# A change to a kernel

A Trainium2 kernel in Tile for eight cores. Each change is traced through the code before it is run; then its result is given, and at the end why.

## The inputs

From the reference program:

~~~python
kernel_name = 'mk_metaformer_d2_conv_nchw128_f904db'
~~~

The reference program's inputs, by name, type and shape, before any split over the cores:

~~~text
x: bfloat16 [32, 128, 32, 32]
L0_conv_gamma: bfloat16 [128]
L0_conv_beta: bfloat16 [128]
L0_conv_w_in: bfloat16 [256, 128]
L0_conv_b_in: bfloat16 [256]
L0_conv_w_ih: bfloat16 [512, 256]
L0_conv_b_ih: bfloat16 [512]
L0_conv_w_hh: bfloat16 [512, 512]
L0_conv_b_hh: bfloat16 [512]
L0_conv_w_out: bfloat16 [128, 512]
L0_conv_b_out: bfloat16 [128]
L0_ffn_router_w: bfloat16 [128, 8]
L0_ffn_router_b: bfloat16 [8]
L0_ffn_expert_w: bfloat16 [8, 128, 128]
L0_ffn_expert_b: bfloat16 [8, 128]
L1_conv_kernel: bfloat16 [128, 9, 1, 128]
L1_conv_bias: bfloat16 [128]
L1_ffn_W: bfloat16 [128, 128]
L1_ffn_V: bfloat16 [128, 128]
L1_ffn_gamma: bfloat16 [128]
L1_ffn_beta: bfloat16 [128]
~~~

## The kernel

This version passes the check below.

~~~python
from contextlib import ExitStack
import concourse.bass as bass
from concourse import mybir
from concourse.libnrt import PhysicalAddress, get_dma_mask_from_physical, logical_to_physical_core_id
from concourse.masks import make_identity
F32, F16, BF = mybir.dt.float32, mybir.dt.float16, mybir.dt.bfloat16
I32 = mybir.dt.int32
AF = mybir.ActivationFunctionType
ALU = mybir.AluOpType
AX = mybir.AxisListType
PSUM = bass.MemoryType.PSUM
GROUPS = [list(range(8))]
WARM = 28
WARM1 = 6
WARM_PE = 36
LATE = range(4, 8)
L, NC_ = 64, 64
TOL = 2.0 ** -7
SM = dict(gamma=0, beta=1, b_in=2, b_ih=4, b_hh=8, b_out=12, cb=13, g1=14, b1=15)
def input_shard_spec():
    return {"x": (("core_a", "core_b", "hbm"), None, None, None)}
def kernel(tc, ins, outs):
    nc = tc.nc
    mm, act, dve, pool = nc.tensor.matmul, nc.scalar.activation, nc.vector, nc.gpsimd
    out = outs[0]
    with tc.tile_pool(name="keep", bufs=1) as kp, tc.tile_pool(name="wk", bufs=2) as wk, \
            tc.tile_pool(name="pr", bufs=2, space=PSUM) as pr, tc.tile_pool(name="pw", bufs=4, space=PSUM) as pw:
        rnn_scope = ExitStack()
        rn = rnn_scope.enter_context(tc.tile_pool(name="rnn", bufs=1))
        dr = rnn_scope.enter_context(tc.tile_pool(name="dr", bufs=3, space=bass.MemoryType.DRAM))
        pre_scope = ExitStack()
        pre = pre_scope.enter_context(tc.tile_pool(name="pre", bufs=1))
        wide = [False, 0]
        def ps(long=False):
            if wide[0]:
                if long:
                    return pr.tile([128, 512], F32, name="accA")
                wide[1] += 1
                if wide[1] % 3 == 0:
                    return pr.tile([128, 512], F32, name="accB")
            return pw.tile([128, 512], F32, name="w")
        x_sb = kp.tile([128, 4096], BF, name="x_sb")
        for i in range(4):
            (nc.sync, nc.scalar)[i % 2].dma_start(out=x_sb[:, i * 1024:(i + 1) * 1024], in_=ins["x"][i].rearrange("c h w -> c (h w)"))
        idf = kp.tile([128, 128], F32, name="idf")
        make_identity(nc, idf[:])
        win_r = pre.tile([128, 2, 128], BF, name="win_r")
        nc.sync.dma_start(out=win_r[:], in_=ins["L0_conv_w_in"].rearrange("(m p) k -> p m k", p=128))
        wih_r = pre.tile([128, 4, 256], BF, name="wih_r")
        nc.scalar.dma_start(out=wih_r[:], in_=ins["L0_conv_w_ih"].rearrange("(m p) k -> p m k", p=128))
        wbig = pre.tile([128, 4, 512], BF, name="wbig")
        nc.sync.dma_start(out=wbig[:], in_=ins["L0_conv_w_hh"].rearrange("(m p) k -> p m k", p=128))
        smb = kp.tile([128, 16], BF, name="smb")
        for n_, (key, name, n) in enumerate((
                ("gamma", "L0_conv_gamma", 1), ("beta", "L0_conv_beta", 1), ("b_in", "L0_conv_b_in", 2),
                ("b_ih", "L0_conv_b_ih", 4), ("b_hh", "L0_conv_b_hh", 4), ("b_out", "L0_conv_b_out", 1),
                ("cb", "L1_conv_bias", 1), ("g1", "L1_ffn_gamma", 1), ("b1", "L1_ffn_beta", 1))):
            nc.sync.dma_start(out=smb[:, SM[key]:SM[key] + n], in_=ins[name].rearrange("(j p) -> p j", p=128))
        wout_r = kp.tile([128, 512], BF, name="wout_r")
        nc.sync.dma_start(out=wout_r[:], in_=ins["L0_conv_w_out"][:, :])
        rw = kp.tile([128, 8], BF, name="rw")
        nc.sync.dma_start(out=rw[:], in_=ins["L0_ffn_router_w"][:, :])
        rb1 = kp.tile([1, 8], BF, name="rb1")
        nc.sync.dma_start(out=rb1[:], in_=ins["L0_ffn_router_b"].rearrange("(o e) -> o e", o=1))
        ew = kp.tile([128, 8, 128], BF, name="ew")
        nc.sync.dma_start(out=ew[:], in_=ins["L0_ffn_expert_w"].rearrange("e d c -> d e c"))
        eb = kp.tile([128, 128], BF, name="eb")
        pool.memset(eb[:], 0.0)
        nc.sync.dma_start(out=eb[8:16, :], in_=ins["L0_ffn_expert_b"][:, :])
        ck = kp.tile([128, 9, 128], BF, name="ck")
        nc.sync.dma_start(out=ck[:], in_=ins["L1_conv_kernel"].rearrange("c k o d -> c (k o) d"))
        w1r = kp.tile([128, 128], BF, name="w1r")
        nc.sync.dma_start(out=w1r[:], in_=ins["L1_ffn_W"][:, :])
        v1r = kp.tile([128, 128], BF, name="v1r")
        nc.sync.dma_start(out=v1r[:], in_=ins["L1_ffn_V"][:, :])
        tch = kp.tile([128, 1], F32, name="tch")
        dve.memset(tch[:], 1.0)
        act(tch[:], tch[:], AF.Sqrt)
        one = kp.tile([128, 128], BF, name="one")
        dve.memset(one[:], 1.0)
        onef = kp.tile([128, 1], F32, name="onef")
        dve.memset(onef[:], 1.0)
        avg = kp.tile([128, 1], BF, name="avg")
        dve.memset(avg[:], 1.0 / 128)
        eps6 = kp.tile([128, 1], F32, name="eps6")
        dve.memset(eps6[:], 1e-6)
        nh = kp.tile([128, 32], F32, name="nh")
        dve.memset(nh[:], -0.5)
        idb = kp.tile([128, 128], BF, name="idb")
        idh = kp.tile([128, 128], F16, name="idh")
        cen = kp.tile([128, 128], BF, name="cen")
        dve.tensor_scalar(out=cen[:], in0=idf[:], scalar1=1.0 / 128, scalar2=None, op0=ALU.subtract)
        cenf = kp.tile([128, 128], F32, name="cenf")
        dve.tensor_scalar(out=cenf[:], in0=idf[:], scalar1=1.0 / 128, scalar2=None, op0=ALU.subtract)
        dve.tensor_copy(idb[:], idf[:])
        dve.tensor_copy(idh[:], idf[:])
        rbp = kp.tile([128, 4, 8], F32, name="rbp")
        for e in range(8):
            pool.memset(rbp[:, :, e:e + 1], -1e-6 * e)
        xg = rn.tile([128, 64, 4, 66], F16, name="xg")
        pool.memset(xg[:, :, :, 0:2], 0.0)
        gt = [kp.tile([128, 512], F16, name=f"gt{i}") for i in range(4)]
        for i in range(4):
            pool.memset(gt[i][:], 0.0)
        def center(xs, n, stat_rhs=None):
            pc = ps()
            mm(pc[:, 0:n], lhsT=cen[:], rhs=xs, start=True, stop=True)
            xc = wk.tile([128, 512], F16, name="xc", bufs=4)
            act(xc[:, 0:n], pc[:, 0:n], AF.Copy)
            yield 1
            sq = wk.tile([128, 512], BF, name="sq")
            act(sq[:, 0:n], pc[:, 0:n], AF.Square)
            yield 1
            pl = ps()
            plv = pl[:, 0:64].rearrange("p (j e) -> p j e", j=4)
            for j in range(n // 128):
                if stat_rhs is not None:
                    mm(plv[:, j, 0:8], lhsT=xc[:, j * 128:(j + 1) * 128], rhs=stat_rhs, start=True, stop=True)
                mm(plv[:, j, 8:9], lhsT=sq[:, j * 128:(j + 1) * 128], rhs=avg[:], start=True, stop=True)
            return xc, plv
        def rstd(plv, n, eps, dt):
            v = wk.tile([128, 4], F32, name="v4", bufs=4)
            j = n // 128
            act(v[:, 0:j], plv[:, 0:j, 8], AF.Copy, bias=eps)
            r = wk.tile([128, 4], dt, name="r4" + ("h" if dt == F16 else "f"), bufs=4)
            pool.tensor_tensor(out=r[:, 0:j], in0=v[:, 0:j], in1=nh[:, 0:j], op=ALU.pow)
            return r
        def spread(r, n=512, pr_=None):
            if pr_ is None:
                pr_ = ps()
            for j in range(n // 128):
                mm(pr_[:, j * 128:(j + 1) * 128], lhsT=r[:, j:j + 1].broadcast_to([128, 128]), rhs=idh[:], start=True, stop=True)
            return pr_
        ln0 = rn.tile([128, 64, 64], F16, name="ln0")
        sq0 = pre.tile([128, 8, 512], BF, name="sq0")
        r0 = kp.tile([128, 32], F16, name="r0")
        s0 = kp.tile([128, 32], F32, name="s0")
        bsum = kp.tile([128, 2, 8], F32, name="bsum")
        whh = kp.tile([128, 4, 512], BF, name="whh")
        wih = kp.tile([128, 2, 512], BF, name="wih")
        wou = kp.tile([128, 4, 128], BF, name="wou")
        win = kp.tile([128, 256], F32, name="win")
        wv1 = kp.tile([128, 2, 128], BF, name="wv1")
        w1T, v1T = wv1[:, 0, :], wv1[:, 1, :]
        pl0 = [pr.tile([128, 16], F32, name="accA"), pr.tile([128, 16], F32, name="accB")]
        dm = pr.tile([128, 128], F32, name="accB")
        def warm(k):
            for _ in range(k):
                mm(dm[:], lhsT=one[:], rhs=one[:], start=True, stop=True)
        def win_transpose():
            p = ps()
            for m in range(2):
                mm(p[:, m * 128:(m + 1) * 128], lhsT=win_r[:, m, :], rhs=idb[:], start=True, stop=True)
            dve.tensor_copy(win[:], p[:, 0:256])
        def transpose(w, k):
            p = ps()
            for m in range(4):
                mm(p[:, m * 128:(m + 1) * 128], lhsT=w[:, m, k * 128:(k + 1) * 128], rhs=idb[:], start=True, stop=True)
            return p
        def sqrts(h):
            sl = slice(16 * h, 16 * h + 16)
            act(s0[:, sl], pl0[h][:], AF.Sqrt, bias=eps6[:])
            with nc.allow_low_precision("fp16 is enough for a scale"):
                dve.reciprocal(out=r0[:, sl], in_=s0[:, sl])
        def variance(j):
            pc = ps()
            mm(pc[:], lhsT=cen[:], rhs=x_sb[:, j * 512:(j + 1) * 512], start=True, stop=True)
            act(sq0[:, j], pc[:], AF.Square)
        def varsum(j):
            for i in range(4):
                c = 4 * (j % 4) + i
                mm(pl0[j // 4][:, c:c + 1], lhsT=sq0[:, j, i * 128:(i + 1) * 128], rhs=avg[:], start=True, stop=True)
        def scale(j):
            pr_ = spread(r0[:, 4 * j:4 * j + 4])
            dve.scalar_tensor_tensor(out=ln0[:, :, 8 * j:8 * (j + 1)].rearrange("c p k -> c k p"),
                                     in0=pr_[:].rearrange("c (k p) -> c k p", p=64), scalar=1.0,
                                     in1=x_sb[:, j * 512:(j + 1) * 512].rearrange("c (k p) -> c k p", p=64),
                                     op0=ALU.mult, op1=ALU.mult, accum_out=bsum[:, 0, j:j + 1])
        def square(j):
            pc = ps()
            mm(pc[:], lhsT=cen[:], rhs=ln0[:, :, 8 * j:8 * j + 8], start=True, stop=True)
            jq = wk.tile([128, 512], BF, name="jk")
            act(jq[:], pc[:], AF.Square, accum_out=bsum[:, 1, j:j + 1])
        ENG = {mybir.EngineType.PE, mybir.EngineType.Activation, mybir.EngineType.DVE}
        order = ExitStack()
        order.enter_context(tc.manual_schedule(engines=ENG))
        warm(24)
        variance(0)
        variance(1)
        for j in range(2, 8):
            varsum(j - 2)
            variance(j)
            if j == 5:
                win_transpose()
                sqrts(0)
            warm(4)
        scale(0)
        scale(1)
        varsum(6)
        varsum(7)
        sqrts(1)
        for j in range(2, 8):
            scale(j)
            square(j - 2)
        square(6)
        square(7)
        psm = ps()
        mm(psm[:, 0:8], lhsT=cenf[:], rhs=bsum[:, 0, :], start=True, stop=True)
        part0 = kp.tile([128, 2], F32, name="part0")
        dve.tensor_reduce(out=part0[:, 0:1], in_=psm[:, 0:8], axis=AX.X, op=ALU.add)
        dve.tensor_reduce(out=part0[:, 1:2], in_=bsum[:, 1, :], axis=AX.X, op=ALU.add)
        sm = kp.tile([128, 16], F32, name="sm")
        dve.tensor_copy(sm[:], smb[:])
        bg = kp.tile([128, 4], F32, name="bg")
        dve.tensor_tensor(out=bg[:], in0=sm[:, 4:8], in1=sm[:, 8:12], op=ALU.add)
        for k in range(2):
            act(wih[:, k, :], transpose(wih_r, k)[:], AF.Copy)
        for k in range(2):
            act(whh[:, k, :], transpose(wbig, k)[:], AF.Copy)
        pw2 = transpose(wbig, 2)
        warm(24)
        act(tch[:], tch[:], AF.Tanh)
        def allreduce(part, tag, k=2):
            every = kp.tile([128, 8, k], F32, name="every" + tag)
            tot = kp.tile([128, k], F32, name="tot" + tag)
            with tc.collective(replica_groups=GROUPS, shared_outs=[every[:]], sems=1) as cc:
                (recv,) = cc.sems
                inc = cc.remote_dma_broadcast_einops(every[:], part[:], remote_sem=recv, repeat="R p f -> S p R f")
                cc.wait_inc(recv, inc, acquire=[every[:]])
            dve.tensor_reduce(out=tot[:], in_=every[:].rearrange("p r f -> p f r"), axis=AX.X, op=ALU.add)
            return tot
        def bn_affine(s1, s2, g, b, tag, now=None):
            mv = kp.tile([128, 6], F32, name="mv" + tag)
            n = 1.0 / 32768
            dve.scalar_tensor_tensor(out=mv[:, 2:3], in0=s1, scalar=n * n, in1=s1, op0=ALU.mult, op1=ALU.mult)
            dve.scalar_tensor_tensor(out=mv[:, 2:3], in0=s2, scalar=n, in1=mv[:, 2:3], op0=ALU.mult, op1=ALU.subtract)
            dve.tensor_scalar(out=mv[:, 2:3], in0=mv[:, 2:3], scalar1=0.0, scalar2=1e-5, op0=ALU.max, op1=ALU.add)
            pool.tensor_tensor(out=mv[:, 1:2], in0=mv[:, 2:3], in1=nh[:, 0:1], op=ALU.pow)
            if now:
                now(mv[:, 1:2])
            dve.tensor_scalar(out=mv[:, 4:5], in0=s1, scalar1=-n, scalar2=None, op0=ALU.mult)
            dve.tensor_tensor(out=mv[:, 3:4], in0=mv[:, 1:2], in1=g, op=ALU.mult)
            dve.scalar_tensor_tensor(out=mv[:, 5:6], in0=mv[:, 4:5], scalar=mv[:, 3:4], in1=b, op0=ALU.mult, op1=ALU.add)
            return mv[:, 3:4], mv[:, 5:6]
        wg = kp.tile([128, 256], F32, name="wg")
        dve.tensor_scalar(out=wg[:], in0=win[:], scalar1=sm[:, 0:1], scalar2=None, op0=ALU.mult)
        tot0 = allreduce(part0, "0")
        wa = kp.tile([128, 256], F16, name="wa")
        wz = kp.tile([128, 256], F16, name="wz")
        def weights0(r):
            dve.tensor_copy(whh[:, 2, :], pw2[:])
            dve.tensor_scalar(out=wa[:], in0=wg[:], scalar1=r, scalar2=None, op0=ALU.mult)
            pz0 = ps()
            mm(pz0[:, 0:256], lhsT=cen[:], rhs=wa[:], start=True, stop=True)
            act(wz[:, 0:128], pz0[:, 0:128], AF.Copy)
            act(wz[:, 128:256], pz0[:, 128:256], AF.Copy)
        a0, c0 = bn_affine(tot0[:, 0:1], tot0[:, 1:2], sm[:, 0:1], sm[:, 1:2], "0", weights0)
        pb = ps()
        for m in range(2):
            mm(pb[:, m:m + 1], lhsT=win[:, m * 128:(m + 1) * 128], rhs=c0, start=True, stop=True)
        bz = kp.tile([128, 2], F32, name="bz")
        dve.tensor_tensor(out=bz[:], in0=pb[:, 0:2], in1=sm[:, 2:4], op=ALU.add)
        dve.tensor_copy(whh[:, 3, :], transpose(wbig, 3)[:])
        def misc():
            p = ps()
            for k in range(4):
                mm(p[:, k * 128:(k + 1) * 128], lhsT=wout_r[:, k * 128:(k + 1) * 128], rhs=idb[:], start=True, stop=True)
            dve.tensor_copy(wou[:].rearrange("p a b -> p (a b)"), p[:])
            yield 1
            p = ps()
            mm(p[:, 256:384], lhsT=w1r[:], rhs=idb[:], start=True, stop=True)
            mm(p[:, 384:512], lhsT=v1r[:], rhs=idb[:], start=True, stop=True)
            dve.tensor_copy(wv1[:].rearrange("p a b -> p (a b)"), p[:, 256:512])
            yield 1
            prb = ps()
            mm(prb[:, 0:8], lhsT=one[0:1, :], rhs=rb1[:], start=True, stop=True)
            dve.tensor_tensor(out=rbp[:], in0=rbp[:], in1=prb[:, None, 0:8].broadcast_to([128, 4, 8]), op=ALU.add)
            yield 1
            pvv = ps()
            mm(pvv[:, 0:128], lhsT=v1r[:], rhs=v1r[:], start=True, stop=True)
            vab = wk.tile([128, 128], F32, name="vab")
            vrs = kp.tile([128, 1], F32, name="vrs")
            act(vab[:], pvv[:, 0:128], AF.Abs, accum_out=vrs[:])
            dve.tensor_scalar(out=bad[:, 0:1], in0=vrs[:], scalar1=1.21, scalar2=None, op0=ALU.is_gt)
        flg = kp.tile([1, 1], I32, name="flg")
        bad = kp.tile([128, 2], F32, name="bad")
        order.close()
        pre_scope.close()
        rn2 = rnn_scope.enter_context(tc.tile_pool(name="rnn2", bufs=1, reuse_waits="tile"))
        HA = rn2.tile([128, L, 2, NC_], F16, name="HA")
        HB = rn2.tile([128, L, 2, NC_], F16, name="HB")
        t2 = kp.tile([128, L, NC_], F16, name="t2")
        ln = kp.tile([128, L, NC_], F16, name="ln")
        order = ExitStack()
        order.enter_context(tc.manual_schedule(engines=ENG))
        hwA = [kp.tile([128, 2, NC_], F16, name=f"hwA{i}") for i in range(2)]
        hwB = [kp.tile([128, 2, NC_], F16, name=f"hwB{i}") for i in range(2)]
        def gates(p0, np_):
            n = 64 * np_
            inp = wk.tile([128, 2, 512], F16, name="inp")
            for m in range(2):
                pz = ps()
                mm(pz[:, 0:n], lhsT=wz[:, m * 128:(m + 1) * 128], rhs=ln0[:, p0:p0 + np_, :], start=True, stop=True)
                th = wk.tile([128, 512], F32, name="th")
                act(th[:, 0:n], pz[:, 0:n], AF.Tanh, bias=bz[:, m:m + 1])
                dve.scalar_tensor_tensor(out=inp[:, m, 0:n], in0=pz[:, 0:n], scalar=bz[:, m:m + 1], in1=th[:, 0:n],
                                         op0=ALU.add, op1=ALU.subtract)
                yield m + 1
            for m in range(4):
                pg = ps()
                for k in range(2):
                    mm(pg[:, 0:n], lhsT=wih[:, k, m * 128:(m + 1) * 128], rhs=inp[:, k, 0:n], start=k == 0, stop=k == 1)
                dst = xg[:, p0:p0 + np_, m, 2:66]
                src = pg[:, 0:n].rearrange("c (p k) -> c p k", p=np_)
                if m % 2 == 0:
                    act(dst, src, AF.Identity, bias=bg[:, m:m + 1])
                else:
                    dve.tensor_scalar(out=dst, in0=src, scalar1=bg[:, m:m + 1], scalar2=None, op0=ALU.add)
                if m % 2:
                    yield 1
        def step(p, shift, hin, hout):
            o = 1 if shift else 2
            g = xg[:, p, :, o:o + NC_]
            if hin is None:
                act(hout[0], g[:, 0:2, :], AF.Tanh)
                act(hout[1], g[:, 2:4, :], AF.Tanh)
                return
            acc = [pr.tile([128, 2, NC_], F32, name="accA"), pr.tile([128, 2, NC_], F32, name="accB")]
            for s in range(2):
                mm(acc[s][:], lhsT=idh[:], rhs=g[:, 2 * s:2 * s + 2, :], start=True, stop=False, skip_group_check=True)
            def w(k, m, last=False):
                mm(acc[m // 2][:, m % 2, :], lhsT=whh[:, k, m * 128:(m + 1) * 128], rhs=hin[k // 2][:, k % 2, :],
                   start=False, stop=last, skip_group_check=True)
            for k in range(2):
                for m in range(4):
                    w(k, m)
            for s in range(2):
                for k in (2, 3):
                    for m in (2 * s, 2 * s + 1):
                        w(k, m, k == 3)
                act(hout[s], acc[s][:], AF.Tanh)
        def post(p0, np_, by_dma, ig):
            P = slice(p0, p0 + np_)
            n, nj = 64 * np_, np_ // 2
            po = ps()
            for k in range(4):
                h = (HA if k < 2 else HB)[:, P, k % 2, :]
                mm(po[:, 0:n], lhsT=wou[:, k, :], rhs=h, start=k == 0, stop=k == 3)
                if k == 1:
                    yield 1
            t = wk.tile([128, 512], F16, name="t", bufs=4)
            dve.scalar_tensor_tensor(out=t[:, 0:n].rearrange("c (p k) -> c p k", p=np_), in0=po[:, 0:n].rearrange("c (p k) -> c p k", p=np_),
                                     scalar=sm[:, 12:13], in1=x_sb[:].rearrange("c (k p) -> c p k", p=L)[:, P, :],
                                     op0=ALU.add, op1=ALU.add)
            yield 2
            xc, plv = yield from center(t[:, 0:n], n, rw[:])
            rs = rstd(plv, n, 1e-5, F32)
            yield 2
            J = slice(0, nj)
            lg = wk.tile([128, 4, 8], F32, name="lg")
            dve.tensor_tensor(out=lg[:, J], in0=plv[:, J, 0:8], in1=rs[:, J, None].broadcast_to([128, nj, 8]), op=ALU.mult)
            dve.tensor_tensor(out=lg[:, J], in0=lg[:, J], in1=rbp[:, J], op=ALU.add)
            m8 = wk.tile([128, 4, 8], F32, name="m8")
            for j in range(nj):
                dve.max(m8[:, j, :], lg[:, j, :])
            s2 = wk.tile([128, 4, 1], F32, name="s2")
            dve.tensor_tensor(out=s2[:, J], in0=m8[:, J, 0:1], in1=m8[:, J, 1:2], op=ALU.add)
            u = wk.tile([128, 4, 8], F32, name="u")
            dve.scalar_tensor_tensor(out=u[:, J], in0=lg[:, J], scalar=2.0, in1=s2[:, J].broadcast_to([128, nj, 8]), op0=ALU.mult, op1=ALU.subtract)
            mk = wk.tile([128, 4, 8], F32, name="mk")
            dve.tensor_tensor(out=mk[:, J], in0=lg[:, J], in1=m8[:, J, 1:2].broadcast_to([128, nj, 8]), op=ALU.is_ge)
            mr = wk.tile([128, 4, 8], F32, name="mr")
            dve.tensor_tensor(out=mr[:, J], in0=mk[:, J], in1=rs[:, J, None].broadcast_to([128, nj, 8]), op=ALU.mult)
            yield 2
            act(u[:, J], u[:, J], AF.Sigmoid)
            gg = wk.tile([128, 4, 16], F16, name="gg", bufs=3)
            dve.tensor_tensor(out=gg[:, J, 0:8], in0=mr[:, J], in1=u[:, J], op=ALU.mult)
            dve.tensor_tensor(out=gg[:, J, 8:16], in0=mk[:, J], in1=u[:, J], op=ALU.mult)
            yield 2
            g16 = gt[ig]
            pt = ps()
            for j in range(nj):
                mm(pt[0:16, j * 128:(j + 1) * 128], lhsT=gg[:, j, :], rhs=idh[:], start=True, stop=True)
            act(g16[0:16, 0:n], pt[0:16, 0:n], AF.Copy)
            ga = wk.tile([128, 8, 512], F16, name="ga")
            for k, e in enumerate(by_dma):
                (nc.sync, nc.gpsimd)[k % 4 == 3].dma_start(out=ga[:, e, 0:n], in_=g16[e:e + 1, None, 0:n].broadcast_to([1, 128, n]))
            if len(by_dma) == 8:
                yield 4
            pes = [wk.tile([128, 512], F16, name=f"pe{e}") for e in range(8)]
            def experts(py, es, first=False):
                if first:
                    mm(py[:, 0:n], lhsT=eb[:], rhs=g16[:, 0:n], start=True, stop=False)
                for e in es:
                    mm(py[:, 0:n], lhsT=ew[:, e, :], rhs=pes[e][:, 0:n], start=False, stop=e == 7)
            py = None
            for e in range(0, 8, 2):
                pgs = []
                for e_ in (e, e + 1):
                    if e_ in by_dma:
                        g_ = ga[:, e_, 0:n]
                    else:
                        pg = ps()
                        for j in range(nj):
                            mm(pg[:, j * 128:(j + 1) * 128], lhsT=gg[:, j, e_:e_ + 1].broadcast_to([128, 128]), rhs=idh[:],
                               start=True, stop=True)
                        g_ = pg[:, 0:n]
                        if e_ % 2:
                            act(ga[:, e_, 0:n], g_, AF.Copy)
                            g_ = ga[:, e_, 0:n]
                    pgs.append(g_)
                for e_, g_ in zip((e, e + 1), pgs):
                    dve.tensor_tensor(out=pes[e_][:, 0:n], in0=g_, in1=xc[:, 0:n], op=ALU.mult)
                yield 1
                if e == 2:
                    py = ps(True)
                if e >= 2:
                    experts(py, (e - 2, e - 1), e == 2)
            experts(py, (6, 7))
            t2b = t2[:, P, :].rearrange("c p k -> c (p k)")
            dve.tensor_tensor(out=t2b, in0=py[:, 0:n], in1=t[:, 0:n], op=ALU.add)
            yield 2
            xc2, plv2 = yield from center(t2b, n)
            r2 = rstd(plv2, n, 1e-6, F16)
            yield 2
            pr2 = spread(r2, n)
            dve.tensor_tensor(out=ln[:, P, :].rearrange("c p k -> c (p k)"), in0=pr2[:, 0:n], in1=xc2[:, 0:n], op=ALU.mult)
        BLOCKS = {8: (0, 0), 16: (8, 1), 24: (16, 2), 32: (24, 3), 40: (32, 0), 48: (40, 1), 56: (48, 2), 60: (56, 3), 64: (60, 0)}
        slots = {}
        def run(gen, slot, at_most=None):
            slots.setdefault(slot, []).append(gen)
        def flush(slot):
            for gen in slots.pop(slot, ()):
                wait = next(gen, -1)
                if wait != -1:
                    run(gen, slot + (wait or 1))
        def zero_first(h):
            dve.memset(h.rearrange("p a (i k) -> p a i k", k=16)[:, :, :, 0:1], 0.0)
        g = gates(36, 2)
        next(g), next(g)
        warm(16)
        for _ in g:
            pass
        def first():
            for p0, np_, wait in ((38, 2, 0), (40, 4, 1), (44, 4, 2)):
                g = gates(p0, np_)
                next(g), next(g)
                yield wait
                next(g)
                if wait:
                    yield 1
                next(g)
                if p0 != 40:
                    yield 1
        f = first()
        next(f)
        run(f, 0)
        for p0, np_, at in ((48, 8, 6), (56, 8, 10), (0, 8, 14), (8, 8, 18), (16, 8, 23), (24, 8, 28), (32, 4, 34)):
            run(gates(p0, np_), at)
        run(misc(), 15)
        hin = None
        for i in range(WARM):
            hout = (hwA[i % 2][:], hwB[i % 2][:])
            step(L - WARM + i, True, hin, hout)
            hin = hout
            flush(i)
        h0 = (kp.tile([128, 2, NC_], F16, name="h0A"), kp.tile([128, 2, NC_], F16, name="h0B"))
        for s in range(2):
            dve.tensor_copy(h0[s][:], hin[s])
            zero_first(h0[s][:])
        guess = hin
        hin = (h0[0][:], h0[1][:])
        for p_ in range(L):
            hout = (HA[:, p_, :, :], HB[:, p_, :, :])
            step(p_, False, hin, hout)
            hin = hout
            if p_ + 1 in BLOCKS:
                b = BLOCKS[p_ + 1]
                run(post(b[0], p_ + 1 - b[0], range(8) if b[0] < 56 else LATE, b[1]), WARM + p_)
            if p_ < L - 1:
                flush(WARM + p_)
        order.close()
        wide[0] = True
        for i in range(WARM + L - 1, max(slots) + 60):
            flush(i)
        assert not slots
        wide[0] = False
        cbr = kp.tile([128, 128], BF, name="cbr")
        pool.memset(cbr[:], 0.0)
        nc.sync.dma_start(out=cbr[0:1, :], in_=ins["L1_conv_bias"].rearrange("(o c) -> o c", o=1))
        cin = [[kp.tile([128, 2, 40], BF, name=f"cin{g}{i}") for i in range(2)] for g in range(2)]
        for g in range(2):
            for i in range(2):
                pool.memset(cin[g][i][:], 0.0)
        x2 = kp.tile([128, 4, 1024], F16, name="x2")
        wxp = kp.tile([128, 4, 8 + 1024], F16, name="wxp")
        pool.memset(wxp[:, :, 0:8], 0.0)
        TAILS = {3: (0, 4), 7: (4, 4), 11: (8, 4), 15: (12, 4), 19: (16, 4), 23: (20, 4), **{r: (r - 1, 2) for r in (25, 27, 29, 31)}}
        w1s = kp.tile([128, len(TAILS)], F32, name="w1s")
        w2s = kp.tile([128, len(TAILS)], F32, name="w2s")
        def row(a, g, r):
            i = slice(2 * g, 2 * g + 2) if g is not None else slice(0, 4)
            return a[:, 32 * (r % 2):32 * (r % 2) + 32, :].rearrange("c p (i k) -> c i k p", k=16)[:, i, r // 2, :]
        ended = [0]
        xls = []
        def tail(r, nr, ib):
            n, last = 128 * nr, r >= 28
            pc = ps()
            mm(pc[:, 0:n], lhsT=cen[:], rhs=x2[:, :, r * 32:(r + nr) * 32], start=True, stop=True)
            xc = wk.tile([128, 512], F16, name="xc", bufs=4)
            sq = wk.tile([128, 512], BF, name="sq")
            if last:
                act(sq[:, 0:n], pc[:, 0:n], AF.Square)
                dve.tensor_copy(xc[:, 0:n], pc[:, 0:n])
            else:
                act(xc[:, 0:n], pc[:, 0:n], AF.Copy)
                yield 1
                act(sq[:, 0:n], pc[:, 0:n], AF.Square)
            yield 2
            pl = ps()[:, 0:64] if nr == 4 else pc[:, 256:320]
            plv = pl.rearrange("p (j e) -> p j e", j=4)
            for j in range(nr):
                mm(plv[:, j, 8:9], lhsT=sq[:, j * 128:(j + 1) * 128], rhs=avg[:], start=True, stop=True)
            rs = rstd(plv, n, 1e-5, F16)
            yield 3
            pr_ = spread(rs, n, None if nr == 4 else pc)
            yield 1
            xl = wk.tile([128, 512], F16, name="xl", bufs=5)
            xls.append(xl)
            for h in range(0, n, 256):
                dve.tensor_tensor(out=xl[:, h:h + 256], in0=pr_[:, h:h + 256], in1=xc[:, h:h + 256], op=ALU.mult)
                yield 1
            yield 1
            ended[0] += ended[0] > 0
            pq = pr.tile([128, 512], F32, name=("accA", "accB")[ended[0] % 2]) if ended[0] else ps()
            mm(pq[:, 0:n], lhsT=w1T, rhs=xl[:, 0:n], start=True, stop=True)
            wx, pqv = wxp[:, :, 8 + r * 32:8 + (r + nr) * 32], pq[:, 0:n].rearrange("c (i t) -> c i t", i=4)
            if r >= 16:
                dve.tensor_scalar(out=wx, in0=pqv, scalar1=1.0, scalar2=0.0, op0=ALU.mult, op1=ALU.add, accum_out=w1s[:, ib:ib + 1])
            else:
                act(wx, pqv, AF.Copy, accum_out=w1s[:, ib:ib + 1])
            yield 4 if r in (16, 20) else 1
            jk = wk.tile([128, 512], BF, name="jk")
            act(jk[:, 0:n], pq[:, 0:n], AF.Square, accum_out=w2s[:, ib:ib + 1])
        def conv():
            with tc.manual_schedule(engines=ENG):
                for g in range(2):
                    dve.tensor_copy(cin[g][0][:, :, 4:36], row(ln, g, 0))
                for r in range(32):
                    pcv = [pr.tile([128, 2, 32], F32, name="accA" if g == 0 else "accB") for g in range(2)]
                    y = wk.tile([128, 4, 32], F16, name="y", bufs=6)
                    for g in range(2):
                        mm(pcv[g][:], lhsT=cbr[:], rhs=one[:, 0:64], start=True, stop=False)
                        for k in range(9):
                            mm(pcv[g][:], lhsT=ck[:, k, :], rhs=cin[g][r % 2][:, :, k:k + 32], start=False, stop=k == 8)
                        if r < 31:
                            dve.scalar_tensor_tensor(out=cin[g][(r + 1) % 2][:, :, 4:36], in0=pcv[g][:], scalar=0.0,
                                                     in1=row(ln, g, r + 1), op0=ALU.max, op1=ALU.add)
                        act(y[:, 2 * g:2 * g + 2, :], pcv[g][:], AF.Relu)
                    pool.tensor_tensor(out=x2[:, :, r * 32:(r + 1) * 32], in0=row(t2, None, r), in1=y[:], op=ALU.add)
                    if r in TAILS:
                        run(tail(*TAILS[r], list(TAILS).index(r)), r + (r < 30) + (r < 28))
                    if r < 31:
                        flush(r)
            ended[0] = 1
            for r in range(31, max(slots) + 20):
                flush(r)
            assert not slots
        slots = {}
        conv()
        df = kp.tile([128, 2, 2, NC_ - 1], F16, name="df")
        vm = kp.tile([128, 1], F32, name="vm")
        for s in range(2):
            dve.tensor_tensor(out=df[:, s], in0=guess[s][:, :, 1:NC_], in1=hin[s][:, :, 0:NC_ - 1], op=ALU.subtract)
        dve.tensor_reduce(out=vm[:], in_=df[:].rearrange("p a b c -> p (a b c)"), axis=AX.X, op=ALU.max, apply_absolute_value=True)
        dve.tensor_scalar(out=bad[:, 1:2], in0=vm[:], scalar1=TOL, scalar2=None, op0=ALU.is_le)
        dve.tensor_scalar(out=bad[:, 1:2], in0=bad[:, 1:2], scalar1=0.5, scalar2=None, op0=ALU.is_lt)
        ys = [kp.tile([128, 128], F16, name=f"ys{i}") for i in range(4)]
        for i in range(4):
            pool.memset(ys[i][:], 0.0)
        yw = [[kp.tile([128, 128], F16, name=f"yw{i}{j}") for j in range(2)] for i in range(4)]
        def vin(i, p, shift):
            o = (0 if shift else 8) + p
            pa = pr.tile([128, 128], F32, name="accA" if i == 0 else "accB") if i < 2 else ps()[:, 0:128]
            mm(pa[:], lhsT=idh[:], rhs=wxp[:, i, o:o + 1017:8], start=True, stop=False)
            return pa
        def vstep(pa, yin, yout):
            mm(pa[:], lhsT=v1T, rhs=yin, start=False, stop=True)
            act(yout, pa[:], AF.Sigmoid)
        def chain(i, ym, outb):
            cur = ys[i][:]
            steps = [(p, True) for p in range(8 - WARM1, 8)] + [(p, False) for p in range(8)]
            pa = vin(i, *steps[0])
            yield
            for n_, (p, shift) in enumerate(steps):
                y = yw[i][p % 2][:] if shift else ym[i][:, p, :]
                vstep(pa, cur, y)
                cur = y
                if p == 7 and shift:
                    dve.memset(cur[:, 0:1], 0.0)
                yield
                if n_ + 1 < len(steps):
                    pa = vin(i, *steps[n_ + 1])
                if not shift:
                    dve.tensor_tensor(out=outb[i][:, p::8], in0=x2[:, i, p::8], in1=cur, op=ALU.add)
                yield
        def norm1(tag):
            part1 = kp.tile([128, 3], F32, name="part1" + tag)
            dve.tensor_reduce(out=part1[:, 0:1], in_=w1s[:], axis=AX.X, op=ALU.add)
            dve.tensor_reduce(out=part1[:, 1:2], in_=w2s[:], axis=AX.X, op=ALU.add)
            dve.tensor_tensor(out=part1[:, 2:3], in0=bad[:, 0:1], in1=bad[:, 1:2], op=ALU.add)
            tot1 = allreduce(part1, "1" + tag, 3)
            a1, c1 = bn_affine(tot1[:, 0:1], tot1[:, 1:2], sm[:, 14:15], sm[:, 15:16], "1" + tag)
            for i in range(4):
                dve.tensor_scalar(out=wxp[:, i, 8:], in0=wxp[:, i, 8:], scalar1=a1, scalar2=c1, op0=ALU.mult, op1=ALU.add)
            return tot1
        dst = out.rearrange("(r i) c h w -> i c r (h w)", i=4)
        rnn_scope.close()
        with tc.tile_pool(name="l1", bufs=1) as l1:
            tot1 = norm1("")
            ym = [l1.tile([128, 8, 128], F16, name=f"ym{i}") for i in range(4)]
            outb = [l1.tile([128, 1024], BF, name=f"outb{i}") for i in range(4)]
            with tc.manual_schedule(engines={mybir.EngineType.PE, mybir.EngineType.Activation}):
                chains = [chain(i, ym, outb) for i in range(4)]
                pd = ps()
                for _ in range(WARM_PE):
                    mm(pd[:, 0:128], lhsT=w1T, rhs=xls[-1][:, 0:128], start=True, stop=True)
                next(chains[0]), next(chains[1])
                n_ = 0
                while chains:
                    at = chains[:2] + (chains[2 + n_ % 2:3 + n_ % 2] if n_ else [])
                    if n_ in (1, 2):
                        next(at[-1])
                    n_ += 1
                    for half in range(2):
                        for c_ in at:
                            if next(c_, -1) == -1 and c_ in chains:
                                chains.remove(c_)
                pf = ps()
                mm(pf[0:1, 0:1], lhsT=tot1[:, 2:3], rhs=onef[:], start=True, stop=True)
            dve.tensor_scalar(out=flg[:], in0=pf[0:1, 0:1], scalar1=0.5, scalar2=None, op0=ALU.is_gt)
            order = ExitStack()
            order.enter_context(tc.manual_schedule(engines={mybir.EngineType.SP, mybir.EngineType.Pool}))
            ev = [l1.tile([128, 7, 1024], BF, name=f"ev{i}") for i in range(4)]
            hear = l1.tile([128, 8, 2], F32, name="hear")
            pieces = [(i, p, p + n_) for i, n_ in ((0, 32), (1, 64), (2, 64), (3, 64)) for p in range(0, 128, n_)]
            pieces[2:4] = [(0, 64, 128)]
            nsem = len(pieces)
            with tc.collective(replica_groups=GROUPS, shared_outs=[e_[:] for e_ in ev] + [hear[:]], sems=nsem + 1) as cc:
                inc = cc.remote_dma_broadcast_einops(hear[:], bad[:], remote_sem=cc.sems[nsem], repeat="R p f -> S p R f")
                for arm in tc.SwitchCoreId([mybir.EngineType.Pool, mybir.EngineType.SP], n=128):
                    me, chip = arm.logical % 8, arm.logical - arm.logical % 8
                    cores = [PhysicalAddress.from_phys(logical_to_physical_core_id(chip + r, 0)) for r in range(8)]
                    masks = [get_dma_mask_from_physical(c_.phys, cores[0].phys) if r else 0 for r, c_ in enumerate(cores)]
                    if me:
                        for k, (i, p, q_) in enumerate(pieces):
                            cc.remote_dma(ev[i][p:q_, me - 1, :], outb[i][p:q_, :], remote_sem=cc.sems[k], pid=cores[0].pnc,
                                          routing_id=cores[0].rid, dma_engine_mask=masks[me])
                    else:
                        cc.wait_entry_barrier(synchronizes=[])
                        for k, (i, p, q_) in enumerate(pieces):
                            for o in {0: (0, 1), 5: (2, 3)}.get(k, ()):
                                (nc.sync, nc.gpsimd)[o % 2].dma_start(out=dst[o][:, 0, :], in_=outb[o][:])
                            cc.wait_inc(cc.sems[k], sum(m_.bit_count() for m_ in masks), acquire=[ev[i][p:q_]])
                            nc.sync.dma_start(out=dst[i][p:q_, 1:8, :], in_=ev[i][p:q_])
                cc.wait_inc(cc.sems[nsem], inc, acquire=[hear[:]])
        redo = nc.values_load(flg[:], min_val=0, max_val=1)
        order.close()
        with tc.If(redo > 0, preferred_fallthrough_block=False):
            with tc.tile_pool(name="fb", bufs=1) as fb:
                xg = fb.tile([128, 64, 4, 66], F16, name="xg2")
                pool.memset(xg[:, :, :, 0:2], 0.0)
                ln0 = fb.tile([128, 64, 64], F16, name="ln02")
                HA = fb.tile([128, L, 2, NC_], F16, name="HA2")
                HB = fb.tile([128, L, 2, NC_], F16, name="HB2")
                for j in range(8):
                    scale(j)
                for q_ in range(8):
                    for _ in gates(8 * q_, 8):
                        pass
                for s_ in range(2):
                    dve.memset((HA, HB)[s_][:, L - 1, :, :], 0.0)
                with tc.For_i(0, 16, 1):
                    for s_ in range(2):
                        dve.tensor_copy(h0[s_][:, :, 1:NC_], (HA, HB)[s_][:, L - 1, :, 0:NC_ - 1])
                        zero_first(h0[s_][:])
                    cur = (h0[0][:], h0[1][:])
                    for p_ in range(L):
                        ho = (HA[:, p_, :, :], HB[:, p_, :, :])
                        step(p_, False, cur, ho)
                        cur = ho
                for b in range(8):
                    for _ in post(8 * b, 8, (), b % 4):
                        pass
                conv()
            norm1("f")
            with tc.tile_pool(name="l1f", bufs=1) as l1:
                ym = [l1.tile([128, 8, 128], F16, name="ymf")] * 4
                outb = [l1.tile([128, 1024], BF, name=f"outbf{i}") for i in range(4)]
                ev = [l1.tile([128, 8, 1024], BF, name=f"evf{i}") for i in range(4)]
                for i in range(4):
                    with tc.For_i(0, 127, 1):
                        cur = ys[i][:]
                        for p_ in range(8):
                            vstep(vin(i, p_, False), cur, ym[i][:, p_, :])
                            cur = ym[i][:, p_, :]
                        dve.tensor_copy(ys[i][:, 1:128], ym[i][:, 7, 0:127])
                    dve.tensor_copy(yw[i][0][:, 1:128], ym[i][:, 7 - WARM1, 0:127])
                    dve.memset(yw[i][0][:, 0:1], 0.0)
                    dve.tensor_copy(ys[i][:], yw[i][0][:])
                    for _ in chain(i, ym, outb):
                        pass
                with tc.collective(replica_groups=GROUPS, shared_outs=[e_[:] for e_ in ev], sems=4) as cc:
                    incs = [cc.remote_dma_broadcast_einops(ev[i][:], outb[i][:], remote_sem=cc.sems[i], repeat="R p f -> S p R f")
                            for i in range(4)]
                    for i in range(4):
                        cc.wait_inc(cc.sems[i], incs[i], acquire=[ev[i][:]])
                for i in range(4):
                    nc.sync.dma_start(out=dst[i], in_=ev[i][:])
~~~

## The check

Each version is built for the chip and then run in the instruction-level simulator with its race detector on. The run must end, and the outputs must be finite and agree with the reference within bounds. A version can fail by a data race, a semaphore race, a deadlock, NaN or inf, wrong values, a read of memory that it has not written, or a refusal by the build. The simulator fills memory that was never written with NaN and refuses most reads of bytes that still belong to an earlier tile. Tile gives a tile its slot at its first write; tiles of one tag take their slots in the order in which the code first writes them, while other ready work may be reordered; a deadlock over slots is found when the kernel is built.

## Change 1, to the kernel above

~~~diff
--- before.py
+++ after.py
@@ -503,9 +503,12 @@
             return a[:, 32 * (r % 2):32 * (r % 2) + 32, :].rearrange("c p (i k) -> c i k p", k=16)[:, i, r // 2, :]
         ended = [0]
         xls = []
+        def free():
+            ended[0] += ended[0] > 0
+            return pr.tile([128, 512], F32, name=("accA", "accB")[ended[0] % 2]) if ended[0] else ps()
         def tail(r, nr, ib):
             n, last = 128 * nr, r >= 28
-            pc = ps()
+            pc = free()
             mm(pc[:, 0:n], lhsT=cen[:], rhs=x2[:, :, r * 32:(r + nr) * 32], start=True, stop=True)
             xc = wk.tile([128, 512], F16, name="xc", bufs=4)
             sq = wk.tile([128, 512], BF, name="sq")
@@ -531,8 +534,7 @@
                 dve.tensor_tensor(out=xl[:, h:h + 256], in0=pr_[:, h:h + 256], in1=xc[:, h:h + 256], op=ALU.mult)
                 yield 1
             yield 1
-            ended[0] += ended[0] > 0
-            pq = pr.tile([128, 512], F32, name=("accA", "accB")[ended[0] % 2]) if ended[0] else ps()
+            pq = free()
             mm(pq[:, 0:n], lhsT=w1T, rhs=xl[:, 0:n], start=True, stop=True)
             wx, pqv = wxp[:, :, 8 + r * 32:8 + (r + nr) * 32], pq[:, 0:n].rearrange("c (i t) -> c i t", i=4)
             if r >= 16:
~~~

### Trace

1. The diff, hunk by hunk.
 - Hunk 1 adds `free()`. It bumps `ended[0]` if positive, then returns a `pr` tile tagged accA (even) or accB (odd); otherwise it returns `ps()`. `pc` in `tail` now comes from it.
 - Hunk 2 replaces the inline choice for `pq` with the same call.
 - No shape, semaphore or SBUF buffer changes. Tags accA and accB have `bufs=2` each.

2. Legality. A `pr` tile [128, 512] F32 is 2048 bytes per partition, one bank, like the `pw` tile. `pl = pc[:, 256:320]` and the spread into `pc[:, 0:256]` still fit. The Trainium skill's PSUM page gives 2 KiB per bank and eight banks; four `pr` plus four `pw` is unchanged.

3. Start times. `run(tail(...), r + (r < 30) + (r < 28))` starts tails 0, 4, 8, 12, 16, 20 at slots 5, 9, 13, 17, 21, 25. Tails 24, 26, 28, 30 start at 27, 29, 30, 31. From start T, a four-row tail squares at T+1, does stats at T+3, spreads at T+6 and takes `pq` at T+10. A two-row tail that is not last has stats at T+3, spread at T+6, its `xl` read at T+7 and `pq` at T+9. A last one has stats at T+2, spread at T+5, `xl` at T+6, `pq` at T+8.

4. First `conv()`. `ended` is 0 during the rows, so `free()` gives `ps()`. After `ended[0] = 1`, flush(31) runs tail 20's spread, then pq16 (2, accA), then pc30 (3, accB). Next come pq20 at 35 (4, A), pq24 at 36 (5, B), pq26 and pq28 at 38 (6 A, 7 B) and pq30 at 39 (8, A).

5. Does pc30 block accB here? It is held from 31 to 37. pq24 takes the other accB slot; pq28 comes at 38, after both are released. For accA, pq16 ends at 35, before pq26. pq20's `jk` is the first entry of slot 39, before pq30. No cycle arises in the first call, and it also relieves `pw` of one tile.

6. Second `conv()`, in the block `with tc.If(redo > 0, ...)`. Python traces it whatever `redo` is at run time, so it is built. Is `ended` reset before it? The only reset, `ended[0] = 1`, stands after the row loop. So this call begins with 8, and every `pc` inside the rows is now a `pr` tile. Before the change only `pq` was, and it is short-lived there.

7. Running the second call by hand: pc0 at 5 is 9 B, pc4 at 9 is 10 A, pc8 at 13 is 11 B, pq0 at 15 is 12 A, pc12 at 17 is 13 B, pq4 at 19 is 14 A. Then pc16 at 21 is 15 B, pq8 at 23 is 16 A, pc20 at 25 is 17 B. Four-row `pc` tiles end at T+1, so one spare slot serves the rows between.

8. At slot 27 tail 24 was registered at r=25, ahead of tail 12's reinsertion at 26. Thus pc24 is 18, accA, and pq12 is 19, accB. At 29 pc26 is 20, accA. At 30 pc28 would be 21, accB.

9. Lifetimes: pc24 serves its stats at 30, spread at 33 and the `xl` read at 34. pc26 lasts to its read at 36. After pc26 takes the slot freed by row 29's `pcv[0]`, both accA slots belong to pc24 and pc26.

10. Row 30 asks again for `pr.tile([128, 2, 32], F32, name="accA"...)`, and its first matmul is written before flush(30). Can pc24 be released first? Its stats matmul `mm(plv[:, j, 8:9], ...)` is in flush(30), behind row 30's matmuls. The rows stand in `with tc.manual_schedule(engines=ENG)`, which fixes PE order. The spread follows the stats. pc26's stats are at 32, later still.

11. So row 30 needs an accA slot that only later PE work frees, and that work cannot pass row 30. Could the choice of slots avoid it? There are just two accA slots and both tiles are already written, so no choice helps.

12. Weighing: operands, banks and the first call close. In the fallback call, pc24 and pc26 fill accA before row 30 on every schedule. The forecast is a slot deadlock found when the kernel is built, ahead of any run.

Verdict before the run: it deadlocks (chance of passing: 4 in 100).

### Result

The version deadlocked.

~~~text
concourse.bass_interp.DeadlockException: Deadlock detected!
Tile accA_10639 (needed by I-10642, InstMatmult from kernel.py::555) is waiting for a slot of tag 'accA' (without tag= or offset=, a tile's tag is its name) of pool 'pr' (bufs=2); all of that tag's slots are held by accA_10555, accA_10633.
If the tiles on a line above must be live at the same time, raise bufs= for their tag or give some of them another tag.
Core 0, ins I-10643, InstMatmult from kernel.py::557 deadlocked waiting for instruction I-10642, InstMatmult from kernel.py::555 to start in instruction I-10643
Core 0, ins I-10644, InstMatmult from kernel.py::557 deadlocked waiting for instruction I-10643, InstMatmult from kernel.py::557 to start in instruction I-10644
Core 0, ins I-10645, InstMatmult from kernel.py::557 deadlocked waiting for instruction I-10644, InstMatmult from kernel.py::557 to start in instruction I-10645
Core 0, ins I-10652, InstTensorScalarPtr from kernel.py::559 deadlocked waiting for instruction I-106
~~~

## Trying a fix

Steps 6 to 11 found it. The waiting accA_10639, first written at line 555, is row 30's `pcv[0]`; the holders accA_10555 and accA_10633 are likely tail 24's and tail 26's `pc`. The second `conv()` inherits `ended[0]` at 8. Each call must begin its rows with it at 0.

~~~diff
--- before.py
+++ after.py
@@ -546,4 +546,5 @@
             act(jk[:, 0:n], pq[:, 0:n], AF.Square, accum_out=w2s[:, ib:ib + 1])
         def conv():
+            ended[0] = 0
             with tc.manual_schedule(engines=ENG):
                 for g in range(2):
~~~

Both calls now take every row-phase `pc` and `pq` from `ps()`, as the first call does, so only `pcv` tiles ask for accA and accB there. After the rows `free()` still serves tail 30's `pc`. The risk is the fallback's `pq` tiles moving into the four `pw` slots, but that is the first call's pattern. In the drain, `pq26` follows the last read of `pc30`, and `pq30` follows `pq20`'s `jk`, so no second slot cycle is expected. Chance of passing: 93 in 100.

The patched version passed the check.

The run confirms that `ended[0] = 0` at the top of `conv()` removes the deadlock; the patched version was not run on a chip. It cures the fault, giving up the stale counter's `pr` tiles for `pq` in the fallback's rows. A reset after the drain loop would also do.

## Why change 1 failed

The deciding rule comes from the code and the message: a tag with bufs=2 gives a third tile no slot until an earlier tile's last accessor is done. Here that accessor, the multiply into `xl` on the vector engine, waits for PE work queued behind the row's own matmuls. Before the change `pc = ps()` took `pw`, so of the tail's tiles `pq` alone met the stale counter, and in the rows its last read came one flush later.

On a chip. The build stops while the instructions are being ordered, so no program exists and nothing reaches a chip.

The trace in hindsight. Steps 6 to 11 decided it, and they hold. The message gives the tag and the line; the call and the row come from the count in steps 7 to 11. The patched version's pass bears out the missing reset.

Step 4 is false in "pq26 and pq28 at 38 (6 A, 7 B)". Tail 28 is put into slot 30 during row 29 before `flush(29)`; tail 26 is reinserted during that flush. So pq28 comes first: 6, accA, and pq26 is 7, accB.

Step 5 inherits this in "pq28 comes at 38, after both are released" for accB, and in placing pq26 on accA. The true accB tile is pq26, also at 38, and pq28 on accA finds the slot pq16 left at 35. The first call still closes, and the total of 8 stands.

To carry over. When a tile moves to another pool tag chosen by a counter kept outside a function, trace every call of that function with the value the previous call left. Then count, at each allocation, which tiles of that tag still have uses that must wait for work behind the new tile's first write in the fixed engine order. It deadlocks where such tiles hold every slot of the tag.
